# A change to a kernel

A Trainium2 kernel in Tile for eight cores. Each change is traced through the code before it is run; then its result is given, and at the end why.

## The inputs

From the reference program:

~~~python
kernel_name = 'mk_decoder_postln_d1_seqx_r8_dc769d'
~~~

The reference program's inputs, by name, type and shape, before any split over the cores:

~~~text
x: bfloat16 [2, 512, 128]
ctx_1024: bfloat16 [2, 32, 128]
L0_attn_ln1_w: bfloat16 [128]
L0_attn_ln1_b: bfloat16 [128]
L0_attn_q_w: bfloat16 [128, 128]
L0_attn_q_b: bfloat16 [128]
L0_attn_k_w: bfloat16 [128, 128]
L0_attn_k_b: bfloat16 [128]
L0_attn_v_w: bfloat16 [128, 128]
L0_attn_v_b: bfloat16 [128]
L0_attn_o_w: bfloat16 [128, 128]
L0_attn_o_b: bfloat16 [128]
L0_attn_ln2_w: bfloat16 [128]
L0_attn_ln2_b: bfloat16 [128]
L0_attn_fc_w: bfloat16 [512, 128]
L0_attn_fc_b: bfloat16 [512]
L0_attn_proj_w: bfloat16 [128, 512]
L0_attn_proj_b: bfloat16 [128]
L0_xattn_Wq: bfloat16 [128, 128]
L0_xattn_bq: bfloat16 [128]
L0_xattn_Wk: bfloat16 [128, 128]
L0_xattn_bk: bfloat16 [128]
L0_xattn_Wv: bfloat16 [128, 128]
L0_xattn_bv: bfloat16 [128]
L0_ffn_w_g: bfloat16 [128, 8]
L0_ffn_c_fc: bfloat16 [8, 128, 512]
L0_ffn_c_proj: bfloat16 [8, 512, 128]
~~~

## The kernel

This version passes the check below.

~~~python
from contextlib import ExitStack
import numpy as np
import ml_dtypes
import concourse.bass as bass
from concourse import mybir
BF = mybir.dt.bfloat16
F32 = mybir.dt.float32
ALU = mybir.AluOpType
ACT = mybir.ActivationFunctionType
AX = mybir.AxisListType
EPS = 1e-5
CAP = 320.0
SCALE = float(1.0 / np.sqrt(128.0))
def input_shard_spec():
    return {
        "x": ("core_a", ("core_b", "hbm"), None),
        "ctx_1024": ("core_a", None, None),
    }
FILL = (11, 3, 1, 5, 0, 0, 0, 0, 0, 0, 0, 0, 5, 8, 5, 6, 1, 16, 5, 9, 4, 5, 0)
RFC, RO, RP, RBK, RBV, RVB, RONE = 0, 4, 5, 6, 7, 8, 32
def _consts():
    bf = ml_dtypes.bfloat16
    p = np.arange(128)
    h, d = p // 8, p % 8
    same_h = h[:, None] == h[None, :]
    picks = np.zeros((128, 2))
    picks[[RVB + 1, RONE], 0] = 1.0
    picks[[RVB + 2, RONE], 1] = 1.0
    first = np.concatenate([np.eye(128), d[:, None] == d[None, :], picks], axis=1)
    collect = np.stack([same_h & (d[None, :] == e) for e in range(8)], axis=1)
    token = 8 * (p % 16) + p // 16
    upper = token[:, None] < token[None, :]
    eight = np.broadcast_to(p[:, None] < 8, (128, 128))
    center = np.eye(128) - 1.0 / 128
    second = np.concatenate([same_h, collect.reshape(128, 1024), center, upper, eight], axis=1)
    before = np.zeros((8, 128, 128))
    for r in range(8):
        before[r, :r, :] = 1.0
    as_bf = lambda a: np.ascontiguousarray(a.astype(np.float32).astype(bf))
    return as_bf(first), as_bf(second), as_bf(before.reshape(1024, 128))
def kernel(tc, ins, outs):
    with tc.manual_schedule():
        _body(tc, ins, outs)
def _body(tc, ins, outs):
    nc = tc.nc
    out = outs[0]
    first_np, second_np, before_np = _consts()
    c_first = nc.inline_tensor(first_np, name="c_first")
    c_second = nc.inline_tensor(second_np, name="c_second")
    c_before = nc.inline_tensor(before_np, name="c_before")
    groups = [list(range(8))]
    with (
        tc.sbuf_pool(name="w", bufs=1) as W,
        tc.sbuf_pool(name="s", bufs=1) as S,
        tc.tile_pool(name="ps", bufs=1, space=bass.MemoryType.PSUM) as P,
        ExitStack() as stack,
    ):
        def psum(bank, shape, dt=F32, name=None):
            return P.tile(shape, dt, name=name or f"ps{bank}", tag=f"b{bank}")
        nc.scalar.preload_act_table_set("natural_log_exp_and_others")
        ones = W.tile([128, 128], BF, name="ones")
        nc.vector.memset(ones[:], 1.0)
        junk = [psum(0, [128, 512], name="junk")]
        fill = iter(FILL)
        def warm(width=128):
            for _ in range(next(fill)):
                nc.tensor.matmul(junk[0][:, 512 - width : 512], lhsT=ones[:], rhs=ones[:, 0:1].to_broadcast([128, width]), start=True, stop=True)
        def load(name, shape, src, eng=None, dt=BF):
            t = W.tile(shape, dt, name=name)
            (eng or nc.sync).dma_start(out=t[:], in_=src)
            return t
        qkvb, rows, rows2 = (W.tile([128, 128], BF, name=n) for n in ("qkvb", "rows", "rows2"))
        nc.vector.memset(qkvb[:], 0.0)
        nc.vector.memset(qkvb[RONE : RONE + 1, :], 1.0)
        nc.vector.memset(rows[:], 0.0)
        nc.vector.memset(rows2[:], 0.0)
        def row(tile, i, key):
            nc.sync.dma_start(out=tile[i : i + 1, :], in_=ins[key][None, :])
        col = lambda k: ins[k][:].rearrange("(p o) -> p o", o=1)
        x_sb = W.tile([128, 128], BF, name="x_sb")
        nc.sync.dma_start(out=x_sb[:], in_=ins["x"][0, :, :].rearrange("(a b) f -> b a f", b=8))
        wq = load("wq", [128, 128], ins["L0_attn_q_w"][:, :], nc.gpsimd)
        first = load("first", [128, 258], c_first[:, :])
        wv = load("wv", [128, 128], ins["L0_attn_v_w"][:, :])
        ln1 = W.tile([128, 2], BF, name="ln1")
        nc.gpsimd.dma_start(out=ln1[:, 0:1], in_=col("L0_attn_ln1_w"))
        wk = load("wk", [128, 128], ins["L0_attn_k_w"][:, :])
        nc.gpsimd.dma_start(out=ln1[:, 1:2], in_=col("L0_attn_ln1_b"))
        row(qkvb, RVB, "L0_attn_v_b")
        row(qkvb, RVB + 1, "L0_attn_k_b")
        row(qkvb, RVB + 2, "L0_attn_q_b")
        fcw = load("fcw", [128, 4, 128], ins["L0_attn_fc_w"].rearrange("(j f) c -> f j c", j=4))
        second = load("second", [128, 1536], c_second[:, :])
        wo = load("wo", [128, 128], ins["L0_attn_o_w"][:, :])
        prw = load("prw", [128, 4, 128], ins["L0_attn_proj_w"].rearrange("c (j f) -> c j f", j=4))
        row(rows, RO, "L0_attn_o_b")
        nc.sync.dma_start(out=rows[RFC : RFC + 4, :], in_=ins["L0_attn_fc_b"][:].rearrange("(j f) -> j f", j=4))
        ln2 = W.tile([128, 2], BF, name="ln2")
        nc.sync.dma_start(out=ln2[:, 0:1], in_=col("L0_attn_ln2_w"))
        nc.sync.dma_start(out=ln2[:, 1:2], in_=col("L0_attn_ln2_b"))
        row(rows, RP, "L0_attn_proj_b")
        cfc, cpr = [], []
        def load_cfc(i):
            cfc.append(load(f"cfc{i}", [128, 4, 512], ins["L0_ffn_c_fc"][4 * i : 4 * i + 4, :, :].rearrange("e d f -> d e f")))
        load_cfc(0)
        ctx = load("ctx", [32, 128], ins["ctx_1024"][0, :, :])
        xwq = load("xwq", [128, 128], ins["L0_xattn_Wq"][:, :])
        xwk = load("xwk", [128, 128], ins["L0_xattn_Wk"][:, :])
        row(rows2, RBK, "L0_xattn_bk")
        row(rows2, RBV, "L0_xattn_bv")
        bq = load("bq", [128, 1], col("L0_xattn_bq"))
        load_cfc(1)
        xwv = load("xwv", [128, 128], ins["L0_xattn_Wv"][:, :])
        wg = load("wg", [128, 8], ins["L0_ffn_w_g"][:, :])
        pid = nc.sync.partition_id()
        before = load("before", [128, 128], c_before[bass.ds(pid * 128, 128), :])
        for i in range(8):
            cpr.append(load(f"cpr{i}", [128, 4, 128], ins["L0_ffn_c_proj"][i, :, :].rearrange("(j f) c -> f j c", j=4)))
        ident, dmat = first[:, 0:128], first[:, 128:256]
        same_h = second[:, 0:128]
        collect = second[:, 128:1152].rearrange("p (e j) -> p e j", e=8)
        center, upper, eight = second[:, 1152:1280], second[:, 1280:1408], second[:, 1408:1536]
        st = W.tile([128, 9], F32, name="st")
        nc.vector.memset(st[:, 6:8], 0.0)
        nc.vector.memset(st[:, 8:9], 128.0 * EPS)
        mhalf = W.tile([128, 1], F32, name="mhalf")
        nc.vector.memset(mhalf[:], -0.5)
        pexp = W.tile([128, 128], BF, name="pexp")
        nc.vector.memset(pexp[:], 0.0)
        vx = W.tile([128, 128], BF, name="vx")
        nc.vector.memset(vx[:], 0.0)
        allc = W.tile([128, 16], BF, name="allc")
        nc.vector.memset(allc[:], 0.0)
        def pick(i, n=128):
            return ident[:, i : i + 1].to_broadcast([128, n])
        def pick1(i):
            return first[:, 256 + i : 257 + i].to_broadcast([128, 128])
        def mm(out, lhsT, rhs, start=False, stop=False, **kw):
            nc.tensor.matmul(out, lhsT=lhsT, rhs=rhs, start=start, stop=stop, **kw)
        def stats(src, name, on_pool=False):
            nc.vector.bn_stats(out=st[:, 0:6], in_=src)
            mv = S.tile([128, 2], F32, name=name + "_mv")
            nc.vector.bn_aggr(out=mv[:], in_=st[:])
            rs = S.tile([128, 1], F32, name=name + "_rs")
            if on_pool:
                nc.gpsimd.tensor_tensor(out=rs[:], in0=mv[:, 1:2], in1=mhalf[:], op=ALU.pow)
            else:
                ln = S.tile([128, 1], F32, name=name + "_ln")
                nc.scalar.activation(out=ln[:], in_=mv[:, 1:2], func=ACT.Ln)
                nc.scalar.activation(out=rs[:], in_=ln[:], func=ACT.Exp, scale=-0.5)
            return mv, rs
        def centered(src, mv, name):
            xc = S.tile([128, 128], F32, name=name)
            nc.vector.tensor_scalar(out=xc[:], in0=src, scalar1=mv[:, 0:1], scalar2=None, op0=ALU.subtract)
            return xc
        def scaled(xc, rs, name, dt=BF):
            o = S.tile([128, 128], dt, name=name)
            nc.vector.tensor_scalar(out=o[:], in0=xc[:], scalar1=rs[:, 0:1], scalar2=None, op0=ALU.mult)
            return o
        every = W.tile([128, 1024], BF, name="every")
        cc = stack.enter_context(tc.collective(replica_groups=groups, shared_outs=[allc[:], every[:]], sems=3))
        warm(256)
        warm()
        spread = W.tile([128, 8, 128], BF, name="spread")
        nc.gpsimd.tensor_copy(
            spread[:].rearrange("p e (h d) -> p e h d", d=8),
            ident.rearrange("p (h e o) -> p e h o", e=8, o=1).to_broadcast([128, 8, 16, 8]),
        )
        mv1, rs1 = stats(x_sb[:], "ln1")
        xc1 = centered(x_sb[:], mv1, "xc1")
        xn = scaled(xc1, rs1, "xn")
        wtp = psum(6, [128, 3, 128], BF)
        wT = W.tile([128, 3, 128], BF, name="wT")
        nc.tensor.transpose(wtp[:, 0, :], wv[:], ident)
        nc.tensor.transpose(wtp[:, 2, :], wq[:], ident)
        nc.tensor.transpose(wtp[:, 1, :], wk[:], ident)
        nc.scalar.copy(wT[:], wtp[:])
        warm()
        tp = psum(1, [128, 128], BF)
        nc.tensor.transpose(tp[:], xn[:], ident)
        xnT = S.tile([128, 128], BF, name="xnT")
        nc.vector.tensor_scalar(out=xnT[:], in0=tp[:], scalar1=ln1[:, 0:1], scalar2=ln1[:, 1:2], op0=ALU.mult, op1=ALU.add)
        v_ps, ka, kb, qa, qb = psum(2, [128, 128]), psum(3, [128, 128]), psum(6, [128, 128]), psum(7, [128, 128]), psum(1, [128, 128])
        warm()
        mm(v_ps[:], qkvb[:], pick(RVB), start=True)
        mm(v_ps[:], wT[:, 0, :], xnT[:], stop=True)
        def project(out, j, bias):
            mm(out[:], wT[:, j, :], xnT[:], start=True)
            mm(out[:], qkvb[:], bias, stop=True)
        project(ka, 1, pick(RVB + 1))
        project(kb, 1, pick1(0))
        vT = S.tile([128, 128], BF, name="vT")
        nc.vector.tensor_copy(vT[:], v_ps[:])
        vr = [psum(4, [128, 4, 128]), psum(5, [128, 4, 128])]
        warm()
        for e in range(4):
            mm(vr[0][:, e, :], spread[:, e, :], vT[:], start=True, stop=True)
        project(qa, 2, pick(RVB + 2))
        for e in range(4, 8):
            mm(vr[1][:, e - 4, :], spread[:, e, :], vT[:], start=True, stop=True)
        project(qb, 2, pick1(1))
        def feature(ya, yb, name):
            ex = S.tile([128, 128], F32, name=name + "_ex")
            nc.scalar.activation(out=ex[:], in_=ya[:], func=ACT.Exp)
            f = S.tile([128, 1, 128], BF, name=name)
            nc.vector.scalar_tensor_tensor(out=f[:, 0, :], in0=ex[:], scalar=1.0, in1=yb[:], op0=ALU.min, op1=ALU.max)
            return f
        def product(out, a, f, n):
            nc.vector.tensor_tensor(out=out, in0=a, in1=f[:].to_broadcast([128, n, 128]), op=ALU.mult)
        fk = feature(ka, kb, "fk")
        pr = S.tile([128, 8, 128], BF, name="pr")
        product(pr[:, 0:4, :], vr[0][:], fk, 4)
        ks = psum(2, [128, 128])
        warm()
        mm(ks[:], dmat, fk[:, 0, :], start=True, stop=True)
        fq = feature(qa, qb, "fq")
        vs = S.tile([128, 4, 128], BF, name="vs")
        nc.scalar.copy(vs[:], vr[1][:])
        kv0, kv1, kv2 = psum(3, [128, 4, 128]), psum(6, [128, 2, 128]), psum(7, [128, 2, 128])
        ftp = psum(0, [128, 4, 128], BF)
        for j in range(4):
            nc.tensor.transpose(ftp[:, j, :], fcw[:, j, :], ident)
        warm()
        mm(kv0[:], dmat, pr[:, 0:4, :], start=True, stop=True)
        product(pr[:, 4:8, :], vs[:], fk, 4)
        fcT = W.tile([128, 4, 128], BF, name="fcT")
        nc.scalar.copy(fcT[:], ftp[:])
        wtp2 = psum(4, [128, 2, 128], BF)
        nc.tensor.transpose(wtp2[:, 0, :], wo[:], ident)
        warm()
        mm(kv1[:], dmat, pr[:, 4:6, :], start=True, stop=True)
        mm(kv2[:], dmat, pr[:, 6:8, :], start=True, stop=True)
        rd = S.tile([128, 128], BF, name="rd")
        nc.vector.tensor_tensor(out=rd[:], in0=ks[:], in1=fq[:, 0, :], op=ALU.mult)
        kvs = S.tile([128, 2, 128], BF, name="kvs")
        nc.scalar.copy(kvs[:], kv1[:])
        rr = S.tile([128, 8, 128], BF, name="rr")
        product(rr[:, 0:4, :], kv0[:], fq, 4)
        den = psum(1, [128, 128])
        warm()
        mm(den[:], same_h, rd[:], start=True, stop=True)
        lden = S.tile([128, 128], F32, name="lden")
        nc.scalar.activation(out=lden[:], in_=den[:], func=ACT.Ln)
        rden = S.tile([128, 128], F32, name="rden")
        nc.scalar.activation(out=rden[:], in_=lden[:], func=ACT.Exp, scale=-1.0)
        product(rr[:, 6:8, :], kv2[:], fq, 2)
        product(rr[:, 4:6, :], kvs[:], fq, 2)
        woT = W.tile([128, 128], BF, name="woT")
        nc.scalar.copy(woT[:], wtp2[:, 0, :])
        ptp = psum(5, [128, 4, 128], BF)
        for j in range(4):
            nc.tensor.transpose(ptp[:, j, :], prw[:, j, :], ident)
        prT = W.tile([128, 4, 128], BF, name="prT")
        nc.scalar.copy(prT[:], ptp[:])
        at = psum(2, [128, 128])
        warm()
        for e in (0, 1, 2, 3):
            mm(at[:], collect[:, e, :], rr[:, e, :], start=(e == 0))
        x1, y1, y1T = psum(3, [128, 128]), psum(6, [128, 128]), psum(7, [128, 128])
        mm(x1[:], ident, x_sb[:], start=True)
        mm(x1[:], pick(RO), rows[:])
        warm()
        for e in (6, 7, 4, 5):
            mm(at[:], collect[:, e, :], rr[:, e, :], stop=(e == 5))
        for acc, l, r in ((y1, ident, x_sb[:]), (y1T, x_sb[:], ident)):
            mm(acc[:], l, r, start=True)
            mm(acc[:], l, r)
        atT = S.tile([128, 128], BF, name="atT")
        nc.vector.tensor_tensor(out=atT[:], in0=at[:], in1=rden[:], op=ALU.mult)
        hp = psum(1, [128, 4, 128])
        for j in range(4):
            mm(hp[:, j, :], rows[:], pick(RFC + j), start=(j == 0), skip_group_check=True)
        warm()
        mm(x1[:], atT[:], woT[:], stop=True)
        mm(y1[:], atT[:], woT[:])
        mm(y1T[:], woT[:], atT[:])
        mv2, rs2 = stats(x1[:], "ln2")
        nc.scalar.preload_act_table_set("gelu_and_others")
        xc2 = centered(x1[:], mv2, "xc2")
        for i in (RO, RP):
            mm(y1[:], pick(i), rows[:])
            mm(y1T[:], rows[:], pick(i))
        ctp = psum(4, [128, 32], BF)
        nc.tensor.transpose(ctp[:], ctx[:], ident[0:32, 0:32])
        ctxT = W.tile([128, 32], BF, name="ctxT")
        nc.vector.tensor_copy(ctxT[:], ctp[:])
        side = psum(5, [128, 512], name="side")
        mm(side[:, 0:128], xwq[:], center, start=True, stop=True)
        xn2 = scaled(xc2, rs2, "xn2")
        wqc = W.tile([128, 128], BF, name="wqc")
        nc.vector.tensor_copy(wqc[:], side[:, 0:128])
        junk[0] = psum(0, [128, 512], name="junk")
        warm()
        tp2 = psum(2, [128, 128], BF)
        nc.tensor.transpose(tp2[:], xn2[:], ident)
        xn2T = S.tile([128, 128], BF, name="xn2T")
        nc.vector.tensor_scalar(out=xn2T[:], in0=tp2[:], scalar1=ln2[:, 0:1], scalar2=ln2[:, 1:2], op0=ALU.mult, op1=ALU.add)
        warm()
        for j in range(4):
            mm(hp[:, j, :], fcT[:, j, :], xn2T[:], stop=(j == 3), skip_group_check=True)
        hT = S.tile([128, 4, 128], BF, name="hT")
        nc.scalar.activation(out=hT[:], in_=hp[:], func=ACT.Gelu)
        nc.scalar.preload_act_table_set("natural_log_exp_and_others")
        mm(side[:, 128:160], xwk[:], ctxT[:], start=True)
        mm(side[:, 128:160], rows2[:], pick(RBK, 32), stop=True)
        kT = W.tile([128, 32], BF, name="kT")
        nc.vector.tensor_copy(kT[:], side[:, 128:160])
        warm()
        mm(side[:, 160:192], wqc[:], kT[:], start=True, stop=True)
        mm(side[:, 192:224], bq[:].to_broadcast([128, 128]), kT[:], start=True, stop=True)
        gm = W.tile([128, 32], BF, name="gm")
        brep = W.tile([128, 32], F32, name="brep")
        nc.vector.tensor_scalar(out=gm[:], in0=side[:, 160:192], scalar1=SCALE, scalar2=None, op0=ALU.mult)
        nc.vector.tensor_scalar(out=brep[:], in0=side[:, 192:224], scalar1=SCALE, scalar2=None, op0=ALU.mult)
        warm()
        for j in range(4):
            mm(y1[:], hT[:, j, :], prT[:, j, :], stop=(j == 3))
        for j in range(4):
            mm(y1T[:], prT[:, j, :], hT[:, j, :], stop=(j == 3))
        mva, rsa = stats(y1[:], "lna", on_pool=True)
        y1Ts = S.tile([128, 128], BF, name="y1Ts")
        nc.vector.tensor_copy(y1Ts[:], y1T[:])
        mm(side[0:32, 224:352], ctxT[:], xwv[:], start=True)
        mm(side[0:32, 224:352], pick(RBV, 32), rows2[:], stop=True)
        mm(side[:, 352:360], ones[:], wg[:], start=True, stop=True)
        warm()
        sc = psum(2, [128, 32])
        mm(sc[:], y1Ts[:], gm[:], start=True, stop=True)
        nsg = W.tile([128, 8], F32, name="nsg")
        nc.scalar.copy(vx[0:32, :], side[0:32, 224:352])
        nc.scalar.mul(nsg[:], side[:, 352:360], -1.0)
        sb = S.tile([128, 32], F32, name="sb")
        nc.vector.scalar_tensor_tensor(out=sb[:], in0=sc[:], scalar=rsa[:, 0:1], in1=brep[:], op0=ALU.mult, op1=ALU.add)
        nmx = S.tile([128, 1], F32, name="nmx")
        nc.vector.tensor_reduce(out=nmx[:], in_=sb[:], axis=AX.X, op=ALU.max, negate=True)
        z = S.tile([128, 128], F32, name="z")
        nc.vector.tensor_scalar(out=z[:], in0=y1[:], scalar1=mva[:, 0:1], scalar2=rsa[:, 0:1], op0=ALU.subtract, op1=ALU.mult)
        ssum = S.tile([128, 1], F32, name="ssum")
        nc.scalar.activation(out=pexp[:, 0:32], in_=sb[:], func=ACT.Exp, bias=nmx[:], accum_out=ssum[:])
        rsum = S.tile([128, 1], F32, name="rsum")
        nc.vector.reciprocal(rsum[:], ssum[:])
        warm()
        tpb = psum(2, [128, 128], BF)
        nc.tensor.transpose(tpb[:], pexp[:], ident)
        pT = S.tile([128, 128], BF, name="pT")
        nc.vector.tensor_copy(pT[:], tpb[:])
        av = psum(4, [128, 128])
        warm()
        mm(av[:], pT[:], vx[:], start=True, stop=True)
        y2 = S.tile([128, 128], F32, name="y2")
        nc.vector.scalar_tensor_tensor(out=y2[:], in0=av[:], scalar=rsum[:, 0:1], in1=z[:], op0=ALU.mult, op1=ALU.add)
        y2b = S.tile([128, 128], BF, name="y2b")
        nc.scalar.copy(y2b[:], y2[:])
        mvb, rsb = stats(y2[:], "lnb")
        nc.scalar.preload_act_table_set("gelu_and_others")
        yc = centered(y2[:], mvb, "yc")
        warm()
        tpr = psum(7, [128, 128], BF)
        nc.tensor.transpose(tpr[:], y2b[:], ident)
        y2T = S.tile([128, 128], BF, name="y2T")
        nc.vector.tensor_copy(y2T[:], tpr[:])
        lg = psum(7, [128, 8])
        warm()
        mm(lg[:], y2T[:], wg[:], start=True, stop=True)
        ub = scaled(yc, rsb, "ub")
        lgs = S.tile([128, 1, 8], F32, name="lgs")
        nc.vector.scalar_tensor_tensor(out=lgs[:, 0, :], in0=nsg[:], scalar=mvb[:, 0:1], in1=lg[:], op0=ALU.mult, op1=ALU.add)
        tpu = psum(2, [128, 128], BF)
        warm()
        nc.tensor.transpose(tpu[:], ub[:], ident)
        m8 = S.tile([128, 8, 1], F32, name="m8")
        nc.vector.max(out=m8[:, :, 0], in_=lgs[:, 0, :])
        uT = S.tile([128, 128], BF, name="uT")
        nc.vector.tensor_copy(uT[:], tpu[:])
        msk = S.tile([128, 2, 8], BF, name="msk")
        nc.vector.tensor_tensor(out=msk[:], in0=lgs[:].to_broadcast([128, 2, 8]), in1=m8[:, 0:2, :].to_broadcast([128, 2, 8]), op=ALU.is_equal)
        mskf = msk[:].rearrange("p a b -> p (a b)")
        dl = S.tile([128, 1], F32, name="dl")
        nc.vector.tensor_scalar(out=dl[:], in0=m8[:, 0, :], scalar1=m8[:, 1, :], scalar2=rsb[:, 0:1], op0=ALU.subtract, op1=ALU.mult)
        th = S.tile([128, 1], F32, name="th")
        nc.scalar.activation(out=th[:], in_=dl[:], func=ACT.Tanh, scale=0.5)
        h2 = [None] * 8
        def up(e):
            t = psum((4, 5, 6)[e % 3], [128, 4, 128])
            for j in range(4):
                mm(t[:, j, :], cfc[e // 4][:, e % 4, 128 * j : 128 * j + 128], uT[:], start=True, stop=True)
            h2[e] = S.tile([128, 4, 128], BF, name=f"h2_{e}")
            nc.scalar.activation(out=h2[e][:], in_=t[:], func=ACT.Gelu)
        ye = [None] * 8
        def down(e):
            ye[e] = psum((1, 2, 7, 0)[e % 4], [128, 128])
            for j in range(4):
                mm(ye[e][:], h2[e][:, j, :], cpr[e][:, j, :], start=(j == 0), stop=(j == 3))
        warm()
        up(0)
        cnt = psum(7, [128, 16])
        mm(cnt[:], ones[:], mskf, start=True, stop=True)
        cnts = S.tile([1, 16], BF, name="cnts")
        nc.vector.tensor_copy(cnts[:], cnt[0:1, :])
        inc = cc.remote_dma_broadcast_einops(allc[0:8, :], cnts[:], remote_sem=cc.sems[0], repeat="R p f -> S (R p) f")
        cc.wait_inc(cc.sems[0], inc, acquire=[allc[:]])
        rk = psum(3, [128, 16])
        mm(rk[:], upper, mskf, start=True)
        up(1)
        u = scaled(yc, rsb, "u", F32)
        pp = S.tile([128, 2, 1], F32, name="pp")
        nc.vector.tensor_scalar(out=pp[:, 0, :], in0=th[:], scalar1=0.5, scalar2=0.5, op0=ALU.mult, op1=ALU.add)
        nc.vector.tensor_scalar(out=pp[:, 1, :], in0=th[:], scalar1=-0.5, scalar2=0.5, op0=ALU.mult, op1=ALU.add)
        wp = S.tile([128, 2, 8], F32, name="wp")
        nc.vector.tensor_tensor(out=wp[:], in0=msk[:], in1=pp[:].to_broadcast([128, 2, 8]), op=ALU.mult)
        acc = [u, None]
        def combine(e):
            nacc = S.tile([128, 128], F32, name=f"acc{e}")
            prev = acc[e % len(acc)]
            if prev is None:
                nc.vector.tensor_scalar(out=nacc[:], in0=ye[e][:], scalar1=we[:, e : e + 1], scalar2=None, op0=ALU.mult)
            else:
                nc.vector.scalar_tensor_tensor(out=nacc[:], in0=ye[e][:], scalar=we[:, e : e + 1], in1=prev[:], op0=ALU.mult, op1=ALU.add)
            acc[e % len(acc)] = nacc
        up(2)
        down(0)
        mm(rk[:], before[:], allc[:])
        mm(rk[:, 8:16], eight, allc[:, 0:8], stop=True)
        up(3)
        down(1)
        wkp = S.tile([128, 16], F32, name="wkp")
        nc.vector.scalar_tensor_tensor(out=wkp[:], in0=rk[:], scalar=CAP, in1=wp[:].rearrange("p a b -> p (a b)"), op0=ALU.is_lt, op1=ALU.mult)
        we = S.tile([128, 8], F32, name="we")
        nc.vector.tensor_tensor(out=we[:], in0=wkp[:, 0:8], in1=wkp[:, 8:16], op=ALU.add)
        up(4)
        down(2)
        up(5)
        combine(0)
        combine(1)
        down(3)
        up(6)
        combine(2)
        down(4)
        up(7)
        nc.scalar.preload_act_table_set("natural_log_exp_and_others")
        combine(3)
        down(5)
        combine(4)
        down(6)
        combine(5)
        both = S.tile([128, 128], F32, name="both")
        nc.vector.tensor_tensor(out=both[:], in0=acc[0][:], in1=acc[1][:], op=ALU.add)
        acc = [both]
        down(7)
        combine(6)
        combine(7)
        acc = acc[0]
        mvc, rsc = stats(acc[:], "lnc")
        ac = centered(acc[:], mvc, "ac")
        fin = scaled(ac, rsc, "fin")
        for h, eng in ((0, nc.sync), (1, nc.scalar)):
            half = every[:, 512 * h : 512 * h + 512]
            inc = cc.remote_dma_broadcast_einops(half, fin[64 * h : 64 * h + 64, :], remote_sem=cc.sems[1 + h], repeat="R (b a) f -> S (R a) (b f)", sizes=dict(b=4))
            cc.wait_inc(cc.sems[1 + h], inc, acquire=[half])
            eng.dma_start(out=out.rearrange("b (p k) c -> (b p) (k c)", k=8)[:, 512 * h : 512 * h + 512], in_=half)
~~~

## The check

Each version is built for the chip and then run in the instruction-level simulator with its race detector on. The run must end, and the outputs must be finite and agree with the reference within bounds. A version can fail by a data race, a semaphore race, a deadlock, NaN or inf, wrong values, a read of memory that it has not written, or a refusal by the build. The simulator fills memory that was never written with NaN and refuses most reads of bytes that still belong to an earlier tile. Tile gives a tile its slot at its first write; tiles of one tag take their slots in the order in which the code first writes them, while other ready work may be reordered; a deadlock over slots is found when the kernel is built. The race detector takes semaphore waits and drains, with what follows from them, as order. Queue order serves between TensorE's matmuls and transposes, except in the row-tile case below; on another engine it does not order a compute instruction's write after an earlier compute instruction's read, whatever the distance. It also counts as data races, when nothing orders them, two engines on one PSUM bank and 32-partition quadrant, reads included; two matmuls from different row tiles of one tiling mode into one bank and quadrant; and two Pool instructions in which different Q7 cores both read or both write the same 16 partitions, the cores being counted from each operand's start partition. A wait on an engine's compute instruction covers its earlier compute instructions. Most reads of SBUF or PSUM bytes last written under another tensor's name are refused, padding included.

## Change 1, to the kernel above

~~~diff
--- before.py
+++ after.py
@@ -77,8 +77,7 @@
         def row(tile, i, key):
             nc.sync.dma_start(out=tile[i : i + 1, :], in_=ins[key][None, :])
         col = lambda k: ins[k][:].rearrange("(p o) -> p o", o=1)
-        x_sb = W.tile([128, 128], BF, name="x_sb")
-        nc.sync.dma_start(out=x_sb[:], in_=ins["x"][0, :, :].rearrange("(a b) f -> b a f", b=8))
+        x_sb = load("x_sb", [128, 128], ins["x"][0, :, :])
         wq = load("wq", [128, 128], ins["L0_attn_q_w"][:, :], nc.gpsimd)
         first = load("first", [128, 258], c_first[:, :])
         wv = load("wv", [128, 128], ins["L0_attn_v_w"][:, :])
@@ -116,6 +115,7 @@
         before = load("before", [128, 128], c_before[bass.ds(pid * 128, 128), :])
         for i in range(8):
             cpr.append(load(f"cpr{i}", [128, 4, 128], ins["L0_ffn_c_proj"][i, :, :].rearrange("(j f) c -> f j c", j=4)))
+        place = first[:, 0:128].rearrange("p (a b) -> p b a", b=8)
         ident, dmat = first[:, 0:128], first[:, 128:256]
         same_h = second[:, 0:128]
         collect = second[:, 128:1152].rearrange("p (e j) -> p e j", e=8)
@@ -177,7 +177,7 @@
         nc.scalar.copy(wT[:], wtp[:])
         warm()
         tp = psum(1, [128, 128], BF)
-        nc.tensor.transpose(tp[:], xn[:], ident)
+        nc.tensor.transpose(tp[:], xn[:], place)
         xnT = S.tile([128, 128], BF, name="xnT")
         nc.vector.tensor_scalar(out=xnT[:], in0=tp[:], scalar1=ln1[:, 0:1], scalar2=ln1[:, 1:2], op0=ALU.mult, op1=ALU.add)
         v_ps, ka, kb, qa, qb = psum(2, [128, 128]), psum(3, [128, 128]), psum(6, [128, 128]), psum(7, [128, 128]), psum(1, [128, 128])
@@ -257,12 +257,12 @@
         for e in (0, 1, 2, 3):
             mm(at[:], collect[:, e, :], rr[:, e, :], start=(e == 0))
         x1, y1, y1T = psum(3, [128, 128]), psum(6, [128, 128]), psum(7, [128, 128])
-        mm(x1[:], ident, x_sb[:], start=True)
+        mm(x1[:], place, x_sb[:], start=True)
         mm(x1[:], pick(RO), rows[:])
         warm()
         for e in (6, 7, 4, 5):
             mm(at[:], collect[:, e, :], rr[:, e, :], stop=(e == 5))
-        for acc, l, r in ((y1, ident, x_sb[:]), (y1T, x_sb[:], ident)):
+        for acc, l, r in ((y1, place, x_sb[:]), (y1T, x_sb[:], place)):
             mm(acc[:], l, r, start=True)
             mm(acc[:], l, r)
         atT = S.tile([128, 128], BF, name="atT")
~~~

### Trace

1. The hunks, in order.
 - `x_sb` is now loaded by `load(...)` from `ins["x"][0, :, :]` with no rearrange. It keeps the same name, pool and queue (sync).
 - `place` is a new view of `first[:, 0:128]`, of shape [128, 8, 16], with inner step 8 and outer step 1.
 - The transpose of `xn` into `tp` (tag b1) takes `place` instead of `ident`.
 - `x1` (b3) takes `place` as lhsT.
 - `y1` (b6) takes `place` as lhsT, and `y1T` (b7) takes it as rhs.
 - No semaphore, tag or tile size changes.

2. Load order. Before, `"(a b) f -> b a f"` with b=8 put token 8a+b at partition 16b+a: partition 0 held token 0, partition 1 token 8, partition 17 token 9, and partition 127 token 127. Now partition t holds token t. The bytes moved are the same 128 rows of 256 B. The destination is all 128 partitions, one row step each, and every element is written once.

3. The matrix `place`. Its flat free index is j = 16b+a, and it reads column 8a+b of the identity. So `place[t, j]` is 1 only for t = 8*(j%16) + j//16. For j=1 that is t=8, for j=17 it is t=9, for j=64 it is t=4, and for j=127 it is t=127. This equals `token = 8 * (p % 16) + p // 16` in `_consts`, so the later `upper` matrix still describes the same token order.

4. Does the transpose apply the permutation on the right side? The Trainium skill's TensorE page gives a PE transpose as in.T @ identity. The existing `nc.tensor.transpose(ctp[:], ctx[:], ident[0:32, 0:32])` turns [32, 128] into [128, 32], which fits the data being stationary and the identity moving. Then `tp[f, j]` is the sum over t of `xn[t, f]*place[t, j]`, which is `xn[token(j), f]`. That is the old `tp`. LN1 statistics are per row, so `stats(x_sb[:], "ln1")`, `xc1` and `xn` only change row order. Each output column receives exactly one 1.

5. Residuals. For `x1` and `y1`, `place.T @ x_sb` gives row j = `x[token(j)]`. For `y1T`, `x_sb.T @ place` gives column j = `x[token(j)]`. The two `mm` calls in the loop still add x twice. The attention terms come from `xnT` and are already in the placed order, so the sums line up.

6. Is any reader of `x_sb` left in the old order? Its readers are `stats`, `centered`, the `x1` matmul and the two-entry loop. All of the matmul readers changed. `fin` and its broadcast, `repeat="R (b a) f -> S (R a) (b f)"`, see partition j as before. No stale reader remains.

7. Are the views legal? Partitions come from dim 0 with one row per step, and the later dims step 8 (16 B) and 1 (2 B) inside the row. The highest element is 7+8*15 = 127, inside the 258-element row. Both operands are bf16 in SBUF, and each holds 128 weights or 128 moving columns. The PSUM outputs stay contiguous, so the transpose's paired 2-byte writes still land on aligned words, 128 of them being an even count.

8. Could the builder refuse a 3-D identity or stationary view? `tp[:]` is [128, 128] while `place` is [128, 8, 16], so the element counts agree and the shapes do not. The kernel already uses 3-D moving operands, as in `mm(kv0[:], dmat, pr[:, 0:4, :], ...)`, but there the output shape matches. No 3-D lhsT existed before. An ISA operand carries up to 4-D step/count pairs, and DoubleRow weights use a 3-D pattern, so the encoding has room. The Trainium skill does not say whether the builder compares shapes or counts, so this stays the open risk.

9. Ordering. `place` reads the same bytes of `first` as `ident` did, written by the one DMA under that name, and the earlier `wv` transpose on TensorE already depends on it. The bank users keep their positions: `tp` in b1, `x1` in b3, `y1` in b6, `y1T` in b7. Each group keeps its `start=True`. No new engine touches any bank.

10. Weighing. The arithmetic closes exactly: the permutation moves from the DMA into `place`. No race, slot or unwritten byte appears. The riskiest new access is `place` as a stationary operand and as transpose identity. It is bounded by its count of 128 within dim-0 partitions, with a possible shape check of the build as the only visible threat. The forecast is a pass.

Verdict before the run: it passes the check (chance of passing: 76 in 100).

### Result

The version was refused by the build.

~~~text
AssertionError: matmul: the stationary operand (lhsT) lowers to [[258, 128], [1, 8], [8, 16]], which must be a [K, M] pattern with exactly one free dimension (got 3 dims including the partition dim); slice or rearrange lhsT so its free dims merge (the compiler back end: "RHS AP can only have one free dimension")
~~~

## Trying a fix

The message refuses `place` as lhsT. In it, 258 is the row length of `first`, 128 the partition count, `[1, 8]` the dim b and `[8, 16]` the dim a. Merging them would need an outer step of 16 * 8 = 128, but it is 1, so two free dims remain where one is allowed. The new `place = ...` line makes that view, and `mm(x1[:], place, ...)` and the `y1` entry use it as stationary; the message names neither, and `x1` comes first in the code. Step 8 asked about a 3-D view but leaned on the encoding's room. A repair must supply the permutation with one free dim. Slicing cannot merge these steps, so one copy into a [128, 128] tile serves both stationary uses, and also makes the transpose's and `y1T`'s moving operands plain.

~~~diff
--- before.py
+++ after.py
@@ -116,5 +116,7 @@
         for i in range(8):
             cpr.append(load(f"cpr{i}", [128, 4, 128], ins["L0_ffn_c_proj"][i, :, :].rearrange("(j f) c -> f j c", j=4)))
-        place = first[:, 0:128].rearrange("p (a b) -> p b a", b=8)
+        placed = W.tile([128, 128], BF, name="placed")
+        nc.vector.tensor_copy(placed[:].rearrange("p (b a) -> p b a", b=8), first[:, 0:128].rearrange("p (a b) -> p b a", b=8))
+        place = placed[:]
         ident, dmat = first[:, 0:128], first[:, 128:256]
         same_h = second[:, 0:128]
~~~

`place` becomes a contiguous [128, 128] bf16 operand with the same zeros and ones, so the stationary rule holds and all operand shapes match their outputs. The copy writes all 128 columns before any matmul reads them, and Tile adds its waits on the DMA of `first` and for TensorE. It costs 256 B per partition and no PSUM. What remains is a second fault hidden by the build refusal; the traced arithmetic gives no sign of one. Chance of passing: 90 in 100.

The patched version passed the check.

The pass confirms that a one-free-dim copy of `place` cures the refusal with the placed order intact; the patched version was not run on a chip. The load without a rearrange stays. Given up is the direct use of the view: the `xn` transpose now also waits for a vector copy. The permutation could instead be built in `_consts` and loaded as a dense matrix.

## Why change 1 failed

The rule is the message's own: the stationary operand of a matmul must be a [K, M] pattern with exactly one free dimension. It counts the dims left after those that can merge have merged, so 128 elements in all do not satisfy it. Before the change the residual matmuls were protected because `ident` is a plain slice of `first` and `x_sb` a plain tile. The token order came from the rearrange in the load of `x_sb`, where no matmul operand had to carry it.

On a chip. The build refuses this version, so no program exists and nothing reaches a chip.

The trace in hindsight. Step 8 went wrong. It raised the right operand, "No 3-D lhsT existed before", then let it go with "the encoding has room", resting on the general operand layout and on the DoubleRow weight pattern. DoubleRow is a separate perf mode with its own weight pattern and says nothing of an ordinary matmul's weights. Room in an encoding does not show that a builder accepts the pattern. The step also put the doubt in element counts against shapes; the limit was on free dims of the stationary side. Step 7 called the views legal after checking partitions, bounds, dtype, operand sizes and the PSUM outputs, but never how many free dims the stationary operand keeps.

The printed code showed the warning: every lhsT in the starting kernel, such as `collect[:, e, :]`, `pick(RO)` or `wT[:, j, :]`, reduces to one free dimension. Among the matmuls' inputs, views of three dims such as `pr[:, 0:4, :]` appear only as rhs, and that one is contiguous, so its free dims merge too; step 8's precedent did not show a pattern like `place` in use.

Steps 2 to 6, on the permutation and its readers, hold: the patched version keeps that arithmetic and passes. Step 10 named the right operand among the riskiest accesses, but the threat it saw was a shape check, which is not the rule that refused the build.

To carry over. When a rearranged view becomes a matmul's lhsT, write out its step and count pairs and check that the free dims merge into one; room in the instruction's encoding, or a 3-D view in use as the moving operand, does not show that the stationary operand may have that form.
